# A change to a kernel

A Trainium2 kernel in Tile for eight cores. Each change is traced through the code before it is run; then its result is given, and at the end why.

## The inputs

From the reference program:

~~~python
kernel_name = 'mk_decoder_postln_d1_seqx_r4_eae3f8'
~~~

The reference program's inputs, by name, type and shape, before any split over the cores:

~~~text
x: bfloat16 [64, 128, 256]
ctx_768: bfloat16 [64, 128, 192]
L0_attn_time_decay: bfloat16 [256]
L0_attn_time_first: bfloat16 [256]
L0_attn_Wk: bfloat16 [256, 256]
L0_attn_Wv: bfloat16 [256, 256]
L0_attn_Wr: bfloat16 [256, 256]
L0_attn_Wo: bfloat16 [256, 256]
L0_attn_ln_gamma: bfloat16 [256]
L0_attn_ln_beta: bfloat16 [256]
L0_xattn_Wq: bfloat16 [256, 512]
L0_xattn_Wk: bfloat16 [192, 512]
L0_xattn_Wv: bfloat16 [192, 512]
L0_xattn_Wout: bfloat16 [512, 256]
L0_xattn_bout: bfloat16 [256]
L0_ffn_group_centroids: bfloat16 [8, 256]
L0_ffn_expert_centroids: bfloat16 [32, 256]
L0_ffn_bias: bfloat16 [32]
L0_ffn_wg: bfloat16 [32, 256, 512]
L0_ffn_wu: bfloat16 [32, 256, 512]
L0_ffn_wd: bfloat16 [32, 512, 256]
L0_ffn_sg: bfloat16 [256, 512]
L0_ffn_su: bfloat16 [256, 512]
L0_ffn_sd: bfloat16 [512, 256]
~~~

## The kernel

This version passes the check below. Parts that the changes do not touch are left out, as marked.

~~~python
import numpy as np
import concourse.bass as bass
import concourse.tile as tile
from concourse import mybir
from concourse.masks import make_identity
F32 = mybir.dt.float32
BF = mybir.dt.bfloat16
I32 = mybir.dt.int32
ALU = mybir.AluOpType
ACT = mybir.ActivationFunctionType
AX = mybir.AxisListType
NT = 8
D = 256
E = 32
CAP = 1280
LCAP = 1024
MAIN = 256
ROW = 132
OOB = 1 << 20
def input_shard_spec():
    return {}
def kernel(tc, ins, outs):
    nc = tc.nc
    out = outs[0]
    pid_sp = nc.sync.partition_id()
    pid_v = nc.vector.partition_id()
    xbuf = nc.dram_tensor("xbuf_rows", [E * LCAP, ROW], F32)
    ybuf = nc.dram_tensor("ybuf_rows", [NT * 128 * 4, D], BF)
    with tc.sbuf_pool(name="const", bufs=1) as cp, \
         tc.sbuf_pool(name="wring", bufs=1) as wp, \
         tc.psum_pool(name="psT", bufs=2) as psT, \
         tc.psum_pool(name="psM", bufs=4) as psM, \
         tc.psum_pool(name="psR", bufs=2) as psR:
        with tc.sbuf_pool(name='pha1', bufs=1) as ap, tc.sbuf_pool(name='pha2', bufs=2) as sp:
            x_sb = ap.tile([128, NT, D], BF, name="x_sb")
            xv = ins["x"].rearrange("(i c) t d -> c t i d", c=8)
            for h in range(2):
                nc.sync.dma_start(out=x_sb[:, 4 * h:4 * h + 4, :], in_=xv[bass.ds(pid_sp, 1), :, 4 * h:4 * h + 4, :])
            watt = {}
            for n in ("Wk", "Wv", "Wr", "Wo"):
                watt[n] = ap.tile([128, 2, D], BF, name="raw" + n)
                nc.scalar.dma_start(out=watt[n][:], in_=ins["L0_attn_" + n].rearrange("(db p) c -> p db c", p=128))
            vecs = {}
            for n, k in (("td", "L0_attn_time_decay"), ("tf", "L0_attn_time_first"), ("gam", "L0_attn_ln_gamma"), ("bet", "L0_attn_ln_beta")):
                t = ap.tile([128, 2], BF, name=n + "b")
                nc.scalar.dma_start(out=t[:], in_=ins[k].rearrange("(db p) -> p db", p=128), allow_slow_non_contiguous=True)
                vecs[n] = t
            ctx_sb = ap.tile([128, NT, 192], BF, name="ctx_sb")
            cv = ins["ctx_768"].rearrange("(i c) t d -> c t i d", c=8)
            nc.sync.dma_start(out=ctx_sb[:], in_=cv[bass.ds(pid_sp, 1)])
            wq = ap.tile([128, 2, 512], BF, name="wq")
            nc.sync.dma_start(out=wq[:], in_=ins["L0_xattn_Wq"].rearrange("(kb p) h -> p kb h", p=128))
            wkx = ap.tile([128, 2, 512], BF, name="wkx")
            wvx = ap.tile([128, 2, 512], BF, name="wvx")
# ... lines 55 to 57 left out
            wout = ap.tile([128, 4, D], BF, name="wout")
            nc.sync.dma_start(out=wout[:], in_=ins["L0_xattn_Wout"].rearrange("(kb p) h -> p kb h", p=128))
            bout = ap.tile([1, D], BF, name="bout")
            nc.sync.dma_start(out=bout[:], in_=ins["L0_xattn_bout"].rearrange("(o d) -> o d", o=1))
            cen = ap.tile([40, D], BF, name="cen")
            nc.sync.dma_start(out=cen[0:8, :], in_=ins["L0_ffn_group_centroids"][:, :])
            nc.sync.dma_start(out=cen[8:40, :], in_=ins["L0_ffn_expert_centroids"][:, :])
            ebias_b = ap.tile([128, E], BF, name="ebias_b")
            nc.sync.dma_start(out=ebias_b[:], in_=ins["L0_ffn_bias"].rearrange("(o d) -> o d", o=1).to_broadcast([128, E]))
            sg = cp.tile([128, 2, 512], BF, name="sg")
            su = cp.tile([128, 2, 512], BF, name="su")
            sd = cp.tile([128, 4, D], BF, name="sd")
# ... lines 70 to 72 left out
            nhalf = cp.tile([128, 8], F32, name="nhalf")
            nc.vector.memset(nhalf[:], -0.5)
            identb = cp.tile([128, 128], BF, name="identb")
            make_identity(nc, identb[:])
            identf = ap.tile([128, 128], F32, name="identf")
            make_identity(nc, identf[:])
            ut = ap.tile([128, 128], BF, name="ut")
# ... lines 80 to 82 left out
            ones128 = ap.tile([128, 128], BF, name="ones128")
            nc.vector.memset(ones128[:], 1.0)
            onesrow = ap.tile([1, 128], BF, name="onesrow")
            nc.vector.memset(onesrow[:], 1.0)
            ebase = ap.tile([128, E], F32, name="ebase")
            nc.gpsimd.iota(ebase[:], pattern=[[LCAP, E]], base=0, channel_multiplier=0, allow_small_or_imprecise_dtypes=True)
            dest = ap.tile([128, NT, 4], F32, name="dest")
            nc.gpsimd.iota(dest[:], pattern=[[512, NT], [1, 4]], base=0, channel_multiplier=4, allow_small_or_imprecise_dtypes=True)
            rowid = ap.tile([128, 8], F32, name="rowid")
            nc.gpsimd.iota(rowid[:], pattern=[[128, 8]], base=0, channel_multiplier=1, allow_small_or_imprecise_dtypes=True)
            zrow = ap.tile([128, 1056], F32, name="zrow")
            nc.vector.memset(zrow[:], 0.0)
            ebias = ap.tile([128, E], F32, name="ebias")
            nc.vector.tensor_copy(ebias[:], ebias_b[:])
            gamf = ap.tile([128, 2], F32, name="gamf")
            betf = ap.tile([128, 2], F32, name="betf")
            nc.vector.tensor_copy(gamf[:], vecs["gam"][:])
            nc.vector.tensor_copy(betf[:], vecs["bet"][:])
            tdf = ap.tile([128, 2], F32, name="tdf")
            tfh = ap.tile([128, 2], F32, name="tfh")
            nc.scalar.activation(tdf[:], vecs["td"][:], ACT.Tanh, scale=0.5)
            nc.vector.tensor_scalar(tdf[:], tdf[:], 0.5, 0.5, ALU.mult, ALU.add)
            nc.scalar.activation(tfh[:], vecs["tf"][:], ACT.Tanh, scale=0.5)
            nc.vector.tensor_scalar(tfh[:], tfh[:], 0.25, 0.25, ALU.mult, ALU.add)
            epsv = cp.tile([128, 2], F32, name="epsv")
            nc.vector.memset(epsv[:, 0:1], 1e-5)
            nc.vector.memset(epsv[:, 1:2], 1e-37)
            selh = ap.tile([8, 8, 128], BF, name="selh")
# ... lines 111 to 113 left out
            zcol = ap.tile([128, 128], F32, name="zcol")
            nc.vector.memset(zcol[:], 0.0)
            Ed = ap.tile([128, 2, 128], F32, name="Ed")
            Fd = ap.tile([128, 2, 128], F32, name="Fd")
            for db in range(2):
                nc.vector.tensor_tensor_scan(Ed[:, db, :], tdf[:, db:db + 1].to_broadcast([128, 128]), zcol[:], 0.5, ALU.mult, ALU.add)
                nc.vector.tensor_scalar(Fd[:, db, :], Ed[:, db, :], -1.0, tfh[:, db:db + 1], ALU.mult, ALU.add)
            reset = ap.tile([128, 4, 128], F32, name="reset")
            nc.vector.memset(reset[:], 1.0)
            nc.vector.memset(reset[:, :, 0:1], 0.0)
            yz = ybuf[:, :].rearrange("(q p r) d -> q p (r d)", p=128, r=8)
            xz = xbuf[:, :].rearrange("(e q p r) w -> q p e (r w)", e=E, p=128, q=LCAP // MAIN)
            for e in range(0, E, 4):
                nc.sync.dma_start(out=xz[0][:, e:e + 4], in_=zrow[:].rearrange("p (e w) -> p e w", e=4))
            for q in range(4):
                nc.sync.dma_start(out=yz[q], in_=zrow[:, 0:1024].bitcast(BF))
            wT = {}
            for n in ("Wk", "Wv", "Wr", "Wo"):
                wT[n] = ap.tile([128, 2, D], BF, name=n + "T")
                pt = psT.tile([128, 2, D], BF, name="tr")
                for cb in range(2):
                    for db in range(2):
                        nc.tensor.transpose(pt[:, cb, db * 128:(db + 1) * 128], watt[n][:, db, cb * 128:(cb + 1) * 128], identb[:])
                nc.any.tensor_copy(wT[n][:], pt[:])
            cenf = ap.tile([40, D], F32, name="cenf")
            cjunk = ap.tile([40, D], F32, name="cjunk")
            css = ap.tile([40, 1], F32, name="css")
# ... lines 141 to 145 left out
            cT = ap.tile([128, 2, 40], F32, name="cT")
            pc = psR.tile([128, 2, 40], F32, name="rt")
# ... lines 148 to 150 left out
            x1 = cp.tile([128, NT, D], F32, name="x1")
            x2 = cp.tile([128, NT, D], F32, name="x2")
            x2Tb = cp.tile([128, 2, NT * 128], BF, name="x2Tb")
            v_all = ap.tile([128, NT, 8, 65], BF, name="v_all")
            nc.gpsimd.memset(v_all[:, :, :, 64:65], 1.0)
            selacc = ap.tile([128, NT + 1, E], BF, name="selacc")
            nc.vector.memset(selacc[:, 0, :], 0.0)
            cnt_sb = ap.tile([128, NT], F32, name="cnt_sb")
            nc.vector.memset(cnt_sb[:], 0.0)
            scatters = []
            def ln_stats(src, n, tag):
                st = sp.tile([128, n, 6], F32, name=tag + "st")
                mv = sp.tile([128, n, 2], F32, name=tag + "mv")
                for j in range(n):
                    nc.vector.bn_stats(st[:, j, :], src[j])
                    nc.vector.bn_aggr(mv[:, j, :], st[:, j, :])
                rs = sp.tile([128, n], F32, name=tag + "rs")
                nc.vector.tensor_scalar(rs[:], mv[:, :, 1], 1e-5, None, ALU.add)
                nc.gpsimd.tensor_tensor(rs[:], rs[:], nhalf[:, 0:n], ALU.pow)
                return mv, rs
            def stage1(g):
                tl = list(range(4 * g, 4 * g + 4))
                xn = sp.tile([128, 4, D], BF, name="xn")
                mv, rs = ln_stats([x_sb[:, i, :] for i in tl], 4, "l1")
                for j, i in enumerate(tl):
                    nc.vector.tensor_scalar(xn[:, j, :], x_sb[:, i, :], mv[:, j, 0:1], rs[:, j:j + 1], ALU.subtract, ALU.mult)
                xnT = sp.tile([128, 2, 512], BF, name="xnT")
                pt = psT.tile([128, 2, 512], BF, name="tr")
                for cb in range(2):
                    for j in range(4):
                        nc.tensor.transpose(pt[:, cb, j * 128:(j + 1) * 128], xn[:, j, cb * 128:(cb + 1) * 128], identb[:])
                    nc.scalar.activation(xnT[:, cb, :], pt[:, cb, :], ACT.Identity, scale=gamf[:, cb:cb + 1], bias=betf[:, cb:cb + 1])
                oT = sp.tile([128, 2, 512], BF, name="oT")
                for db in range(2):
                    ps = {}
                    for n in ("Wk", "Wv", "Wr"):
                        ps[n] = psM.tile([128, 512], F32, name="mm")
                        for cb in range(2):
                            nc.tensor.matmul(ps[n][:], wT[n][:, cb, db * 128:(db + 1) * 128], xnT[:, cb, :], start=cb == 0, stop=cb == 1)
                    th = sp.tile([128, 512], F32, name="th")
                    nc.scalar.activation(th[:], ps["Wr"][:], ACT.Tanh, scale=0.5)
                    ksb = sp.tile([128, 512], F32, name="ksb")
                    nc.scalar.copy(ksb[:], ps["Wk"][:])
                    kv = sp.tile([128, 4, 128], F32, name="kv")
                    nc.vector.tensor_tensor(kv[:].rearrange("p a b -> p (a b)"), ksb[:], ps["Wv"][:], ALU.mult)
                    m1 = sp.tile([128, 4, 128], F32, name="m1")
                    nc.vector.tensor_tensor(m1[:], kv[:], Ed[:, db:db + 1, :].to_broadcast([128, 4, 128]), ALU.mult)
                    m2 = sp.tile([128, 4, 128], F32, name="m2")
                    nc.gpsimd.tensor_tensor(m2[:], kv[:], Fd[:, db:db + 1, :].to_broadcast([128, 4, 128]), ALU.mult)
                    S = sp.tile([128, 512], F32, name="S")
                    nc.vector.tensor_tensor_scan(S[:], reset[:].rearrange("p a b -> p (a b)"), m1[:].rearrange("p a b -> p (a b)"), 0.0, ALU.mult, ALU.add)
                    nc.vector.tensor_tensor(S[:], S[:], m2[:].rearrange("p a b -> p (a b)"), ALU.add)
                    nc.vector.scalar_tensor_tensor(oT[:, db, :], th[:], 1.0, S[:], ALU.add, ALU.mult)
                for j, i in enumerate(tl):
                    pa = psM.tile([128, D], F32, name="mm")
                    for cb in range(2):
                        nc.tensor.matmul(pa[:], oT[:, cb, j * 128:(j + 1) * 128], wT["Wo"][:, cb, :], start=cb == 0, stop=cb == 1)
                    nc.vector.tensor_tensor(x1[:, i, :], pa[:], x_sb[:, i, :], ALU.add)
                mv, rs = ln_stats([x1[:, i, :] for i in tl], 4, "l2")
                nb = sp.tile([128, 4], F32, name="l2nb")
                nc.vector.scalar_tensor_tensor(nb[:], mv[:, :, 0], -1.0, rs[:], ALU.mult, ALU.mult)
                x1b = sp.tile([128, 4, D], BF, name="x1b")
                for j, i in enumerate(tl):
                    nc.scalar.activation(x1b[:, j, :], x1[:, i, :], ACT.Identity, scale=rs[:, j:j + 1], bias=nb[:, j:j + 1])
                return x1b, rs
            def proj_kv(g):
                tl = list(range(4 * g, 4 * g + 4))
                cxT = sp.tile([128, 2, 512], BF, name="cxT")
                pt = psT.tile([128, 2, 512], BF, name="tr")
                for j, i in enumerate(tl):
                    nc.tensor.transpose(pt[:, 0, j * 128:(j + 1) * 128], ctx_sb[:, i, 0:128], identb[:])
                    nc.tensor.transpose(pt[0:64, 1, j * 128:(j + 1) * 128], ctx_sb[:, i, 128:192], identb[:])
                nc.vector.tensor_copy(cxT[:, 0, :], pt[:, 0, :])
                nc.vector.tensor_copy(cxT[0:64, 1, :], pt[0:64, 1, :])
                kT = sp.tile([128, 4, 512], BF, name="kT")
                for hb in range(4):
                    pk = psM.tile([128, 512], F32, name="mm")
                    nc.tensor.matmul(pk[:], wkx[:, 0, hb * 128:(hb + 1) * 128], cxT[:, 0, :], start=True, stop=False)
                    nc.tensor.matmul(pk[:], wkx[0:64, 1, hb * 128:(hb + 1) * 128], cxT[0:64, 1, :], start=False, stop=True)
                    nc.scalar.copy(kT[:, hb, :], pk[:])
                for j, i in enumerate(tl):
                    js = slice(j * 128, (j + 1) * 128)
                    pv = psM.tile([128, 512], F32, name="mm")
                    nc.tensor.matmul(pv[:], cxT[:, 0, js], wvx[:, 0, :], start=True, stop=False)
                    nc.tensor.matmul(pv[:], cxT[0:64, 1, js], wvx[0:64, 1, :], start=False, stop=True)
                    nc.scalar.copy(v_all[:, i, :, 0:64], pv[:].rearrange("p (h d) -> p h d", h=8))
                return kT
            def proj_q(x1b):
                x1T = sp.tile([128, 2, 512], BF, name="x1T")
                pt = psT.tile([128, 2, 512], BF, name="tr")
                for cb in range(2):
                    for j in range(4):
                        nc.tensor.transpose(pt[:, cb, j * 128:(j + 1) * 128], x1b[:, j, cb * 128:(cb + 1) * 128], identb[:])
                nc.vector.tensor_copy(x1T[:], pt[:])
                qT = sp.tile([128, 4, 512], BF, name="qT")
                for hb in range(4):
                    pq = psM.tile([128, 512], F32, name="mm")
                    for cb in range(2):
                        nc.tensor.matmul(pq[:], wq[:, cb, hb * 128:(hb + 1) * 128], x1T[:, cb, :], start=cb == 0, stop=cb == 1)
                    nc.scalar.mul(qT[:, hb, :], pq[:], 0.125)
                return qT
# ... lines 252 to 254 left out
            for g in range(2):
# ... lines 256 to 261 left out
                for j, i in enumerate(tl):
                    js = slice(j * 128, (j + 1) * 128)
                    nmx = sp.tile([128, 2, 4], BF, name="nmx")
                    for par in range(2):
                        s = psM.tile([128, 4, 128], F32, name="mm")
# ... lines 267 to 270 left out
                    pm = psT.tile([8, 128], BF, name="tr")
                    nc.tensor.transpose(pm[:], nmx[:].rearrange("p a b -> p (a b)"), identb[:])
                    nmT = sp.tile([8, 128], BF, name="nmT")
                    nc.vector.tensor_copy(nmT[:], pm[:])
                    pT = sp.tile([128, 2, 4, 128], BF, name="pT")
                    for par in range(2):
                        s = psM.tile([128, 4, 128], F32, name="mm")
# ... lines 278 to 282 left out
                    ob = sp.tile([128, 8, 64], BF, name="ob")
                    rl = sp.tile([128, 8], F32, name="rl")
                    for hf in range(2):
                        po = psM.tile([128, 4, 65], F32, name="mm")
# ... lines 287 to 292 left out
                    pt = psT.tile([128, 4, 128], BF, name="tr")
# ... lines 294 to 296 left out
                    aT = sp.tile([128, 4, 128], BF, name="aT")
                    nc.scalar.copy(aT[:], pt[:])
                    pa = psM.tile([128, D], F32, name="mm")
# ... lines 300 to 302 left out
                    x2p = sp.tile([128, D], F32, name="x2p")
                    nc.vector.scalar_tensor_tensor(x2p[:], x1[:, i, :], rs1[:, j:j + 1], pa[:], ALU.mult, ALU.add)
                    st = sp.tile([128, 6], F32, name="l3st")
                    mv = sp.tile([128, 2], F32, name="l3mv")
                    nc.vector.bn_stats(st[:], x2p[:])
                    nc.vector.bn_aggr(mv[:], st[:])
                    vp = sp.tile([128, 2], F32, name="vp")
                    nc.vector.tensor_tensor(vp[:], mv[:, 1:2].to_broadcast([128, 2]), epsv[:], ALU.add)
                    rp = sp.tile([128, 2], F32, name="rp")
                    nc.gpsimd.tensor_tensor(rp[:], vp[:], nhalf[:, 0:2], ALU.pow)
                    nb = sp.tile([128, 1], F32, name="l3nb")
                    nc.vector.scalar_tensor_tensor(nb[:], mv[:, 0:1], -1.0, rp[:, 0:1], ALU.mult, ALU.mult)
                    nc.scalar.activation(x2[:, i, :], x2p[:], ACT.Identity, scale=rp[:, 0:1], bias=nb[:])
                    rows = sp.tile([128, 4, ROW], F32, name="rows")
# ... lines 317 to 319 left out
                    rinv = sp.tile([128, 1], F32, name="rinv")
                    nc.vector.scalar_tensor_tensor(rinv[:], vp[:, 0:1], rp[:, 0:1], rp[:, 1:2], ALU.mult, ALU.mult)
                    nc.vector.tensor_scalar(rinv[:], rinv[:], 1.0 / 16.0, 1e12, ALU.mult, ALU.min)
                    rt = psR.tile([128, 512], F32, name="rt")
# ... lines 324 to 326 left out
                    xTf = sp.tile([128, 2, 128], F32, name="xTf")
# ... lines 328 to 332 left out
                    gsc = sp.tile([128, 8], F32, name="gsc")
                    nc.vector.tensor_copy(gsc[:], pr[:, 0:8])
                    g8 = sp.tile([128, 8], F32, name="g8")
                    nc.vector.max(g8[:], gsc[:])
                    gpen = sp.tile([128, 8], F32, name="gpen")
                    nc.vector.tensor_scalar(gpen[:], gsc[:], g8[:, 3:4], -1e9, ALU.is_lt, ALU.mult)
                    es = sp.tile([128, E], F32, name="es")
# ... lines 340 to 342 left out
                    t8 = sp.tile([128, 8], F32, name="t8")
                    nc.vector.max(t8[:], es[:])
                    nt0 = sp.tile([128, 1], F32, name="nt0")
                    nc.vector.tensor_scalar(nt0[:], t8[:, 0:1], -1.0, None, ALU.mult)
                    ge = sp.tile([128, 4], F32, name="ge")
                    gs = sp.tile([128, 1], F32, name="gs")
                    nc.scalar.activation(ge[:], t8[:, 0:4], ACT.Exp, bias=nt0[:], accum_out=gs[:])
                    nc.vector.reciprocal(gs[:], gs[:])
                    sel = sp.tile([128, E], BF, name="sel")
# ... lines 352 to 359 left out
                    t1 = sp.tile([128, E], F32, name="t1")
                    nc.vector.tensor_tensor(t1[:], pp, ebase[:], ALU.add)
                    oh = sp.tile([128, 4, E], F32, name="oh")
# ... lines 363 to 365 left out
                    slf = sp.tile([128, 4], F32, name="slf")
                    nc.vector.tensor_reduce(slf[:], oh[:], AX.X, ALU.add)
                    sli = sp.tile([128, 4], I32, name="sli")
# ... lines 369 to 380 left out
            cnt_all = ap.tile([128, 8, NT], F32, name="cnt_all")
# ... lines 382 to 385 left out
            cn = ap.tile([32, NT, 8], F32, name="cn")
            nc.vector.tensor_copy(cn[:], cnt_all[0:32].rearrange("p c i -> p i c"))
            pre = ap.tile([32, 64], F32, name="pre")
            one32 = ap.tile([32, 128], F32, name="one32")
# ... lines 390 to 392 left out
            lo = ap.tile([32, 64], F32, name="lo")
            nc.vector.tensor_tensor(lo[:], pre[:], cnf, ALU.subtract)
            nc.vector.tensor_scalar(lo[:], lo[:], float(CAP), None, ALU.min)
            kept = ap.tile([32, 8, NT], F32, name="kept")
            nc.vector.scalar_tensor_tensor(kept[:].rearrange("p c i -> p i c"), pre[:].rearrange("p (i c) -> p i c", c=8), float(CAP),
                                           lo[:].rearrange("p (i c) -> p i c", c=8), ALU.min, ALU.subtract)
            nk = ap.tile([32, 1], F32, name="nk")
            nc.vector.tensor_reduce(nk[:], kept[:, bass.ds(pid_v, 1), :], AX.XY, ALU.add)
            nkb = ap.tile([32, 128], F32, name="nkb")
            nc.vector.tensor_scalar(nkb[:], one32[:], nk[:], None, ALU.mult)
            pn = psR.tile([128, E], F32, name="rt")
            nc.tensor.matmul(pn[:], nkb[:], identf[0:32, 0:32], start=True, stop=True)
            nbc = ap.tile([128, E], F32, name="nbc")
            nc.vector.tensor_copy(nbc[:], pn[:])
            pen = cp.tile([128, E, 8], F32, name="pen")
            nc.vector.tensor_tensor(pen[:], rowid[:].unsqueeze(1).to_broadcast([128, E, 8]),
                                    nbc[:].unsqueeze(2).to_broadcast([128, E, 8]), ALU.is_ge)
            mxf = ap.tile([128, 1], F32, name="mxf")
            nc.vector.tensor_reduce(mxf[:], nbc[:], AX.X, ALU.max)
            mxi = cp.tile([128, 1], I32, name="mxi")
            nc.vector.tensor_copy(mxi[:], mxf[:])
        with tc.sbuf_pool(name='phc', bufs=2) as sp, tc.sbuf_pool(name='phc1', bufs=1) as lp:
            xs = x1
            for g in range(2):
                hT = sp.tile([128, 4, 512], BF, name="shT")
                for hb in range(4):
                    pg = psM.tile([128, 512], F32, name="mm")
                    pu = psM.tile([128, 512], F32, name="mm")
                    for kb in range(2):
                        nc.tensor.matmul(pg[:], sg[:, kb, hb * 128:(hb + 1) * 128], x2Tb[:, kb, g * 512:(g + 1) * 512], start=kb == 0, stop=kb == 1)
                    for kb in range(2):
                        nc.tensor.matmul(pu[:], su[:, kb, hb * 128:(hb + 1) * 128], x2Tb[:, kb, g * 512:(g + 1) * 512], start=kb == 0, stop=kb == 1)
                    sl = sp.tile([128, 512], BF, name="silu")
                    nc.scalar.activation(sl[:], pg[:], ACT.Silu)
                    nc.vector.tensor_tensor(hT[:, hb, :], sl[:], pu[:], ALU.mult)
                for j in range(4):
                    i = 4 * g + j
                    py = psR.tile([128, D], F32, name="rt")
                    for hb in range(4):
                        nc.tensor.matmul(py[:], hT[:, hb, j * 128:(j + 1) * 128], sd[:, hb, :], start=hb == 0, stop=hb == 3)
                    nc.vector.tensor_tensor(xs[:, i, :], py[:], x2[:, i, :], ALU.add)
            yscat = []
            def expert_rows(xr, wg, wu, wd, pen_ap, nck):
                n = nck * 128
                pt = psT.tile([128, 2, n], BF, name="tr")
                xb = xr[:].rearrange("p c w -> p (c w)").bitcast(BF).rearrange("p (c w) -> p c w", c=nck)
                for c in range(nck):
                    for kb in range(2):
                        nc.tensor.transpose(pt[:, kb, c * 128:(c + 1) * 128], xb[:, c, kb * 128:(kb + 1) * 128], identb[:])
                xT = sp.tile([128, 2, n], BF, name="xT")
                nc.vector.tensor_copy(xT[:], pt[:])
                hT = sp.tile([128, 4, n], BF, name="hT")
                for h2 in range(2):
                    pg = psM.tile([128, 2, n], F32, name="mm")
                    pu = psM.tile([128, 2, n], F32, name="mm")
                    for p_, w_ in ((pg, wg), (pu, wu)):
                        for q in range(2):
                            hb = 2 * h2 + q
                            for kb in range(2):
                                nc.tensor.matmul(p_[:, q, :], w_[:, kb, hb * 128:(hb + 1) * 128], xT[:, kb, :], start=kb == 0, stop=kb == 1)
                    sl = sp.tile([128, 2, n], BF, name="silu")
                    nc.scalar.activation(sl[:], pg[:], ACT.Silu)
                    nc.vector.tensor_tensor(hT[:, 2 * h2:2 * h2 + 2, :], sl[:], pu[:], ALU.mult)
                rfx = xr
                di = sp.tile([128, nck], I32, name="di")
                nc.vector.scalar_tensor_tensor(di[:], pen_ap, float(OOB), rfx[:, :, 128], ALU.mult, ALU.add)
                for c in range(nck):
                    py = psR.tile([128, D], F32, name="rt")
                    for hb in range(4):
                        nc.tensor.matmul(py[:], hT[:, hb, c * 128:(c + 1) * 128], wd[:, hb, :], start=hb == 0, stop=hb == 3)
                    ysb = sp.tile([128, D], BF, name="ysb", bufs=4)
                    nc.scalar.activation(ysb[:], py[:], ACT.Copy, scale=rfx[:, c, 129:130])
                    s = nc.gpsimd.indirect_dma_start(
                        out=ybuf[:, :], out_offset=bass.IndirectOffsetOnAxis(ap=di[:, c:c + 1], axis=0),
                        in_=ysb[:], in_offset=None, bounds_check=NT * 512 - 1, oob_is_err=False)
                    for o in yscat:
                        tc.declare_no_dep(s.ins, o.ins, reason="rows never share a destination")
                    yscat.append(s)
            wgd = ins["L0_ffn_wg"].rearrange("e (kb p) h -> p e kb h", p=128)
            wud = ins["L0_ffn_wu"].rearrange("e (kb p) h -> p e kb h", p=128)
            wdd = ins["L0_ffn_wd"].rearrange("e (kb p) h -> p e kb h", p=128)
            for e in range(E):
                wg = wp.tile([128, 2, 512], BF, name="wg", bufs=6)
                wu = wp.tile([128, 2, 512], BF, name="wu", bufs=6)
                wd = wp.tile([128, 4, D], BF, name="wd", bufs=6)
                nc.sync.dma_start(out=wg[:], in_=wgd[:, e])
                nc.sync.dma_start(out=wu[:], in_=wud[:, e])
                nc.sync.dma_start(out=wd[:], in_=wdd[:, e])
                xr = sp.tile([128, MAIN // 128, ROW], F32, name="xr", bufs=4)
                nc.scalar.dma_start(out=xr[:], in_=xbuf[e * LCAP:e * LCAP + MAIN, :].rearrange("(c p) w -> p c w", p=128))
                expert_rows(xr, wg, wu, wd, pen[:, e, 0:MAIN // 128], MAIN // 128)
            mx = nc.values_load(mxi[0:1, 0:1], min_val=0, max_val=LCAP)
            with tc.If(mx > MAIN):
                with tc.For_i(0, E, 1) as ei:
                    wg = sp.tile([128, 2, 512], BF, name="fwg", bufs=1)
                    wu = sp.tile([128, 2, 512], BF, name="fwu", bufs=1)
                    wd = sp.tile([128, 4, D], BF, name="fwd", bufs=1)
                    nc.sync.dma_start(out=wg[:], in_=wgd[:, bass.ds(ei, 1)].rearrange("p o k h -> p (o k) h"))
                    nc.sync.dma_start(out=wu[:], in_=wud[:, bass.ds(ei, 1)].rearrange("p o k h -> p (o k) h"))
                    nc.sync.dma_start(out=wd[:], in_=wdd[:, bass.ds(ei, 1)].rearrange("p o k h -> p (o k) h"))
                    penf = sp.tile([128, 8], F32, name="penf", bufs=1)
                    nc.vector.tensor_copy(penf[:], pen[:, bass.ds(ei, 1), :].rearrange("p o c -> p (o c)"))
                    for c in range(MAIN // 128, LCAP // 128):
                        xr = sp.tile([128, 1, ROW], F32, name="fxr", bufs=1)
                        nc.sync.dma_start(out=xr[:, 0, :], in_=xbuf[bass.ds(ei * LCAP + c * 128, 128), :])
                        expert_rows(xr, wg, wu, wd, penf[:, c:c + 1], 1)
            yv = ybuf[:, :].rearrange("(i p k) d -> i p (k d)", p=128, k=4)
            fin = lp.tile([128, NT, D], BF, name="fin")
            every = lp.tile([128, 8, NT, D], BF, name="every")
            for i in range(NT):
                yb = sp.tile([128, 4, D], BF, name="yb", bufs=4)
                nc.sync.dma_start(out=yb[:].rearrange("p k d -> p (k d)"), in_=yv[i])
                pf = psM.tile([128, D], F32, name="mm")
                for k in range(4):
                    nc.tensor.matmul(pf[:], identb[:], yb[:, k, :], start=k == 0, stop=k == 3)
                nc.vector.tensor_tensor(xs[:, i, :], pf[:], xs[:, i, :], ALU.add)
                mv, rs = ln_stats([xs[:, i, :]], 1, "l4")
                nc.vector.tensor_scalar(fin[:, i, :], xs[:, i, :], mv[:, 0, 0:1], rs[:, 0:1], ALU.subtract, ALU.mult)
            with tc.collective(replica_groups=[list(range(8))], shared_outs=[every[:]], sems=1) as cc:
                (recv,) = cc.sems
                cc.remote_dma_broadcast_einops(every[:].rearrange("p r i d -> p r (i d)"), fin[:].rearrange("p i d -> p (i d)"),
                                               remote_sem=recv, repeat="R p f -> S p R f")
                cc.wait_inc(recv, 16, acquire=[every[:]])
            ov = out.rearrange("(i r) t d -> t r i d", r=8)
            for r in range(8):
                eng = nc.sync if r % 2 == 0 else nc.scalar
                eng.dma_start(out=ov[:, r], in_=every[:, r])
~~~

## The check

Each version is built for the chip and then run in the instruction-level simulator with its race detector on. The run must end, and the outputs must be finite and agree with the reference within bounds. A version can fail by a data race, a semaphore race, a deadlock, NaN or inf, wrong values, a read of memory that it has not written, or a refusal by the build. The simulator fills memory that was never written with NaN and refuses most reads of bytes that still belong to an earlier tile. Tile gives a tile its slot at its first write; tiles of one tag take their slots in the order in which the code first writes them, while other ready work may be reordered; a deadlock over slots is found when the kernel is built. The race detector takes semaphore waits and drains, with what follows from them, as order. Queue order serves between TensorE's matmuls and transposes, except in the row-tile case below; on another engine it does not order a compute instruction's write after an earlier compute instruction's read, whatever the distance. It also counts as data races, when nothing orders them, two engines on one PSUM bank and 32-partition quadrant, reads included; two matmuls from different row tiles of one tiling mode into one bank and quadrant; and two Pool instructions in which different Q7 cores both read or both write the same 16 partitions, the cores being counted from each operand's start partition. A wait on an engine's compute instruction covers its earlier compute instructions. Most reads of SBUF or PSUM bytes last written under another tensor's name are refused, padding included.

## Change 1, to the kernel above

~~~diff
--- before.py
+++ after.py
@@ -17,6 +17,8 @@
 MAIN = 256
 ROW = 132
 OOB = 1 << 20
+NP = 5
+ENG = mybir.EngineType
 def input_shard_spec():
     return {}
 def kernel(tc, ins, outs):
@@ -31,6 +33,18 @@
          tc.psum_pool(name="psT", bufs=2) as psT, \
          tc.psum_pool(name="psM", bufs=4) as psM, \
          tc.psum_pool(name="psR", bufs=2) as psR:
+        wgd = ins["L0_ffn_wg"].rearrange("e (kb p) h -> p e kb h", p=128)
+        wud = ins["L0_ffn_wu"].rearrange("e (kb p) h -> p e kb h", p=128)
+        wdd = ins["L0_ffn_wd"].rearrange("e (kb p) h -> p e kb h", p=128)
+        def load_pair(pool, j):
+            wg = pool.tile([128, 2, 2, 512], BF, name="wg", bufs=NP)
+            wu = pool.tile([128, 2, 2, 512], BF, name="wu", bufs=NP)
+            wd = pool.tile([128, 2, 4, D], BF, name="wd", bufs=NP)
+            nc.sync.dma_start(out=wg[:], in_=wgd[:, 2 * j:2 * j + 2])
+            nc.sync.dma_start(out=wu[:], in_=wud[:, 2 * j:2 * j + 2])
+            nc.sync.dma_start(out=wd[:], in_=wdd[:, 2 * j:2 * j + 2])
+            return wg, wu, wd
+        wpairs = []
         with tc.sbuf_pool(name='pha1', bufs=1) as ap, tc.sbuf_pool(name='pha2', bufs=2) as sp:
             x_sb = ap.tile([128, NT, D], BF, name="x_sb")
             xv = ins["x"].rearrange("(i c) t d -> c t i d", c=8)
@@ -90,7 +104,7 @@
             nc.gpsimd.iota(dest[:], pattern=[[512, NT], [1, 4]], base=0, channel_multiplier=4, allow_small_or_imprecise_dtypes=True)
             rowid = ap.tile([128, 8], F32, name="rowid")
             nc.gpsimd.iota(rowid[:], pattern=[[128, 8]], base=0, channel_multiplier=1, allow_small_or_imprecise_dtypes=True)
-            zrow = ap.tile([128, 1056], F32, name="zrow")
+            zrow = ap.tile([128, 264], F32, name="zrow")
             nc.vector.memset(zrow[:], 0.0)
             ebias = ap.tile([128, E], F32, name="ebias")
             nc.vector.tensor_copy(ebias[:], ebias_b[:])
@@ -124,9 +138,11 @@
             yz = ybuf[:, :].rearrange("(q p r) d -> q p (r d)", p=128, r=8)
             xz = xbuf[:, :].rearrange("(e q p r) w -> q p e (r w)", e=E, p=128, q=LCAP // MAIN)
             for e in range(0, E, 4):
-                nc.sync.dma_start(out=xz[0][:, e:e + 4], in_=zrow[:].rearrange("p (e w) -> p e w", e=4))
+                nc.sync.dma_start(out=xz[0][:, e:e + 4], in_=zrow[:].unsqueeze(1).to_broadcast([128, 4, 264]))
             for q in range(4):
-                nc.sync.dma_start(out=yz[q], in_=zrow[:, 0:1024].bitcast(BF))
+                nc.sync.dma_start(out=yz[q].rearrange("p (r d) -> p r d", r=4), in_=zrow[:, 0:256].bitcast(BF).unsqueeze(1).to_broadcast([128, 4, 512]))
+            for j in range(NP):
+                wpairs.append(load_pair(wp, j))
             wT = {}
             for n in ("Wk", "Wv", "Wr", "Wo"):
                 wT[n] = ap.tile([128, 2, D], BF, name=n + "T")
@@ -170,24 +186,24 @@
                 return mv, rs
             def stage1(g):
                 tl = list(range(4 * g, 4 * g + 4))
-                xn = sp.tile([128, 4, D], BF, name="xn")
+                xn = sp.tile([128, 4, D], BF, name="xn", bufs=1)
                 mv, rs = ln_stats([x_sb[:, i, :] for i in tl], 4, "l1")
                 for j, i in enumerate(tl):
                     nc.vector.tensor_scalar(xn[:, j, :], x_sb[:, i, :], mv[:, j, 0:1], rs[:, j:j + 1], ALU.subtract, ALU.mult)
-                xnT = sp.tile([128, 2, 512], BF, name="xnT")
+                xnT = sp.tile([128, 2, 512], BF, name="xnT", bufs=1)
                 pt = psT.tile([128, 2, 512], BF, name="tr")
                 for cb in range(2):
                     for j in range(4):
                         nc.tensor.transpose(pt[:, cb, j * 128:(j + 1) * 128], xn[:, j, cb * 128:(cb + 1) * 128], identb[:])
                     nc.scalar.activation(xnT[:, cb, :], pt[:, cb, :], ACT.Identity, scale=gamf[:, cb:cb + 1], bias=betf[:, cb:cb + 1])
-                oT = sp.tile([128, 2, 512], BF, name="oT")
+                oT = sp.tile([128, 2, 512], BF, name="oT", bufs=1)
                 for db in range(2):
                     ps = {}
                     for n in ("Wk", "Wv", "Wr"):
                         ps[n] = psM.tile([128, 512], F32, name="mm")
                         for cb in range(2):
                             nc.tensor.matmul(ps[n][:], wT[n][:, cb, db * 128:(db + 1) * 128], xnT[:, cb, :], start=cb == 0, stop=cb == 1)
-                    th = sp.tile([128, 512], F32, name="th")
+                    th = sp.tile([128, 512], BF, name="th")
                     nc.scalar.activation(th[:], ps["Wr"][:], ACT.Tanh, scale=0.5)
                     ksb = sp.tile([128, 512], F32, name="ksb")
                     nc.scalar.copy(ksb[:], ps["Wk"][:])
@@ -209,13 +225,13 @@
                 mv, rs = ln_stats([x1[:, i, :] for i in tl], 4, "l2")
                 nb = sp.tile([128, 4], F32, name="l2nb")
                 nc.vector.scalar_tensor_tensor(nb[:], mv[:, :, 0], -1.0, rs[:], ALU.mult, ALU.mult)
-                x1b = sp.tile([128, 4, D], BF, name="x1b")
+                x1b = sp.tile([128, 4, D], BF, name="x1b", bufs=1)
                 for j, i in enumerate(tl):
                     nc.scalar.activation(x1b[:, j, :], x1[:, i, :], ACT.Identity, scale=rs[:, j:j + 1], bias=nb[:, j:j + 1])
                 return x1b, rs
             def proj_kv(g):
                 tl = list(range(4 * g, 4 * g + 4))
-                cxT = sp.tile([128, 2, 512], BF, name="cxT")
+                cxT = sp.tile([128, 2, 512], BF, name="cxT", bufs=1)
                 pt = psT.tile([128, 2, 512], BF, name="tr")
                 for j, i in enumerate(tl):
                     nc.tensor.transpose(pt[:, 0, j * 128:(j + 1) * 128], ctx_sb[:, i, 0:128], identb[:])
@@ -236,7 +252,7 @@
                     nc.scalar.copy(v_all[:, i, :, 0:64], pv[:].rearrange("p (h d) -> p h d", h=8))
                 return kT
             def proj_q(x1b):
-                x1T = sp.tile([128, 2, 512], BF, name="x1T")
+                x1T = sp.tile([128, 2, 512], BF, name="x1T", bufs=1)
                 pt = psT.tile([128, 2, 512], BF, name="tr")
                 for cb in range(2):
                     for j in range(4):
@@ -407,11 +423,19 @@
             pen = cp.tile([128, E, 8], F32, name="pen")
             nc.vector.tensor_tensor(pen[:], rowid[:].unsqueeze(1).to_broadcast([128, E, 8]),
                                     nbc[:].unsqueeze(2).to_broadcast([128, E, 8]), ALU.is_ge)
+            nf = ap.tile([128, 2, E], F32, name="nf")
+            nc.vector.tensor_scalar(nf[:, 0, :], nbc[:], 1.0, float(MAIN), ALU.max, ALU.min)
+            nc.vector.tensor_scalar(nf[:, 1, :], nbc[:], 128.0, float(D - 1), ALU.is_gt, ALU.mult)
+            nc.vector.tensor_scalar(nf[:, 1, :], nf[:, 1, :], 1.0, None, ALU.add)
+            nint = cp.tile([128, 2, E], I32, name="nint")
+            nc.vector.tensor_copy(nint[:], nf[:])
             mxf = ap.tile([128, 1], F32, name="mxf")
             nc.vector.tensor_reduce(mxf[:], nbc[:], AX.X, ALU.max)
             mxi = cp.tile([128, 1], I32, name="mxi")
             nc.vector.tensor_copy(mxi[:], mxf[:])
         with tc.sbuf_pool(name='phc', bufs=2) as sp, tc.sbuf_pool(name='phc1', bufs=1) as lp:
+            wp2_cm = tc.sbuf_pool(name='wring2', bufs=1)
+            wp2 = wp2_cm.__enter__()
             xs = x1
             for g in range(2):
                 hT = sp.tile([128, 4, 512], BF, name="shT")
@@ -432,6 +456,77 @@
                         nc.tensor.matmul(py[:], hT[:, hb, j * 128:(j + 1) * 128], sd[:, hb, :], start=hb == 0, stop=hb == 3)
                     nc.vector.tensor_tensor(xs[:, i, :], py[:], x2[:, i, :], ALU.add)
             yscat = []
+            hTs, sls, ysbs = [], [], []
+            for q in range(3):
+                hTs.append(lp.tile([128, 4, MAIN], BF, name="hT%d" % q))
+                nc.gpsimd.memset(hTs[q][:], 0.0)
+                ysbs.append(lp.tile([128, 2, D], BF, name="ysb%d" % q))
+                nc.gpsimd.memset(ysbs[q][:], 0.0)
+                sls.append([])
+                for h2 in range(2):
+                    sls[q].append(lp.tile([128, 2, MAIN], BF, name="sl%d%d" % (q, h2)))
+                    nc.gpsimd.memset(sls[q][h2][:], 0.0)
+            def set_shapes(b):
+                for eng, et in ((nc.tensor, ENG.PE), (nc.scalar, ENG.Activation), (nc.vector, ENG.DVE)):
+                    for w in range(2):
+                        if w == 1 and et == ENG.DVE:
+                            continue
+                        _, vals = nc.values_load_multi_w_load_instructions(
+                            nint[0:1, w, 4 * b:4 * b + 4], engines=[et], min_val=1, max_val=MAIN, skip_runtime_bounds_check_because="clamped on the vector engine")
+                        base = 16 * w + 4 * (b % 4)
+                        regs = [eng.shape_register(base + q) for q in range(4)]
+                        if w == 0 and et != ENG.PE:
+                            eng.move_shape(regs, [[(1, v), (MAIN, 2), (1, 1), (1, 1)] for v in vals])
+                        else:
+                            eng.move_shape(regs, [[(1, v), (1, 1), (1, 1), (1, 1)] for v in vals])
+            def sr(eng, e, w):
+                return eng.shape_register(16 * w + e % 16)
+            def scatter_rows(src, idx):
+                s = nc.gpsimd.indirect_dma_start(
+                    out=ybuf[:, :], out_offset=bass.IndirectOffsetOnAxis(ap=idx, axis=0),
+                    in_=src, in_offset=None, bounds_check=NT * 512 - 1, oob_is_err=False)
+                for o in yscat:
+                    tc.declare_no_dep(s.ins, o.ins, reason="rows never share a destination")
+                yscat.append(s)
+            def expert_main(e, xr, wg, wu, wd):
+                pt = psT.tile([128, 2, MAIN], BF, name="tr")
+                xb = xr.rearrange("p c w -> p (c w)").bitcast(BF).rearrange("p (c w) -> p c w", c=2)
+                for c in range(2):
+                    for kb in range(2):
+                        nc.tensor.transpose(pt[:, kb, c * 128:(c + 1) * 128], xb[:, c, kb * 128:(kb + 1) * 128], identb[:])
+                xT = sp.tile([128, 2, MAIN], BF, name="xT")
+                vr = sr(nc.vector, e, 0)
+                nc.vector.tensor_copy(xT[:].shape_from_register(vr), pt[:].shape_from_register(vr))
+                hT = hTs[e % 3]
+                tr, ar = sr(nc.tensor, e, 0), sr(nc.scalar, e, 0)
+                for h2 in range(2):
+                    pg = psM.tile([128, 2, MAIN], F32, name="mm")
+                    pu = psM.tile([128, 2, MAIN], F32, name="mm")
+                    for p_, w_ in ((pg, wg), (pu, wu)):
+                        for q in range(2):
+                            hb = 2 * h2 + q
+                            for kb in range(2):
+                                nc.tensor.matmul(p_[:, q, :].shape_from_register(tr), w_[:, kb, hb * 128:(hb + 1) * 128],
+                                                 xT[:, kb, :].shape_from_register(tr), start=kb == 0, stop=kb == 1)
+                    sl = sls[e % 3][h2]
+                    nc.scalar.activation(sl[:].shape_from_register(ar), pg[:].shape_from_register(ar), ACT.Silu)
+                    nc.vector.tensor_tensor(hT[:, 2 * h2:2 * h2 + 2, :], sl[:], pu[:], ALU.mult)
+                di = sp.tile([128, 2], I32, name="di")
+                nc.vector.scalar_tensor_tensor(di[:], pen[:, e, 0:2], float(OOB), xr[:, :, 128], ALU.mult, ALU.add)
+                ysb = ysbs[e % 3]
+                py = psR.tile([128, 2, D], F32, name="rt")
+                tr, ar = sr(nc.tensor, e, 1), sr(nc.scalar, e, 1)
+                for c in range(2):
+                    for hb in range(4):
+                        o_, w_ = py[:, c, :], wd[:, hb, :]
+                        if c == 1:
+                            o_, w_ = o_.shape_from_register(tr), w_.shape_from_register(tr)
+                        nc.tensor.matmul(o_, hT[:, hb, c * 128:(c + 1) * 128], w_, start=hb == 0, stop=hb == 3)
+                    o_, i_ = ysb[:, c, :], py[:, c, :]
+                    if c == 1:
+                        o_, i_ = o_.shape_from_register(ar), i_.shape_from_register(ar)
+                    nc.scalar.activation(o_, i_, ACT.Copy, scale=xr[:, c, 129:130])
+                    scatter_rows(ysb[:, c, :], di[:, c:c + 1])
             def expert_rows(xr, wg, wu, wd, pen_ap, nck):
                 n = nck * 128
                 pt = psT.tile([128, 2, n], BF, name="tr")
@@ -439,9 +534,9 @@
                 for c in range(nck):
                     for kb in range(2):
                         nc.tensor.transpose(pt[:, kb, c * 128:(c + 1) * 128], xb[:, c, kb * 128:(kb + 1) * 128], identb[:])
-                xT = sp.tile([128, 2, n], BF, name="xT")
+                xT = sp.tile([128, 2, n], BF, name="fxT")
                 nc.vector.tensor_copy(xT[:], pt[:])
-                hT = sp.tile([128, 4, n], BF, name="hT")
+                hT = sp.tile([128, 4, n], BF, name="fhT")
                 for h2 in range(2):
                     pg = psM.tile([128, 2, n], F32, name="mm")
                     pu = psM.tile([128, 2, n], F32, name="mm")
@@ -450,37 +545,33 @@
                             hb = 2 * h2 + q
                             for kb in range(2):
                                 nc.tensor.matmul(p_[:, q, :], w_[:, kb, hb * 128:(hb + 1) * 128], xT[:, kb, :], start=kb == 0, stop=kb == 1)
-                    sl = sp.tile([128, 2, n], BF, name="silu")
+                    sl = sp.tile([128, 2, n], BF, name="fsilu")
                     nc.scalar.activation(sl[:], pg[:], ACT.Silu)
                     nc.vector.tensor_tensor(hT[:, 2 * h2:2 * h2 + 2, :], sl[:], pu[:], ALU.mult)
                 rfx = xr
-                di = sp.tile([128, nck], I32, name="di")
+                di = sp.tile([128, nck], I32, name="fdi")
                 nc.vector.scalar_tensor_tensor(di[:], pen_ap, float(OOB), rfx[:, :, 128], ALU.mult, ALU.add)
                 for c in range(nck):
                     py = psR.tile([128, D], F32, name="rt")
                     for hb in range(4):
                         nc.tensor.matmul(py[:], hT[:, hb, c * 128:(c + 1) * 128], wd[:, hb, :], start=hb == 0, stop=hb == 3)
-                    ysb = sp.tile([128, D], BF, name="ysb", bufs=4)
+                    ysb = sp.tile([128, D], BF, name="fysb")
                     nc.scalar.activation(ysb[:], py[:], ACT.Copy, scale=rfx[:, c, 129:130])
-                    s = nc.gpsimd.indirect_dma_start(
-                        out=ybuf[:, :], out_offset=bass.IndirectOffsetOnAxis(ap=di[:, c:c + 1], axis=0),
-                        in_=ysb[:], in_offset=None, bounds_check=NT * 512 - 1, oob_is_err=False)
-                    for o in yscat:
-                        tc.declare_no_dep(s.ins, o.ins, reason="rows never share a destination")
-                    yscat.append(s)
-            wgd = ins["L0_ffn_wg"].rearrange("e (kb p) h -> p e kb h", p=128)
-            wud = ins["L0_ffn_wu"].rearrange("e (kb p) h -> p e kb h", p=128)
-            wdd = ins["L0_ffn_wd"].rearrange("e (kb p) h -> p e kb h", p=128)
-            for e in range(E):
-                wg = wp.tile([128, 2, 512], BF, name="wg", bufs=6)
-                wu = wp.tile([128, 2, 512], BF, name="wu", bufs=6)
-                wd = wp.tile([128, 4, D], BF, name="wd", bufs=6)
-                nc.sync.dma_start(out=wg[:], in_=wgd[:, e])
-                nc.sync.dma_start(out=wu[:], in_=wud[:, e])
-                nc.sync.dma_start(out=wd[:], in_=wdd[:, e])
-                xr = sp.tile([128, MAIN // 128, ROW], F32, name="xr", bufs=4)
-                nc.scalar.dma_start(out=xr[:], in_=xbuf[e * LCAP:e * LCAP + MAIN, :].rearrange("(c p) w -> p c w", p=128))
-                expert_rows(xr, wg, wu, wd, pen[:, e, 0:MAIN // 128], MAIN // 128)
+                    scatter_rows(ysb[:], di[:, c:c + 1])
+            for j in range(NP, 2 * NP):
+                wpairs.append(load_pair(wp2, j))
+            xrv = xbuf[:, :].rearrange("(e r) w -> e r w", e=E)
+            for j in range(E // 2):
+                if j % 2 == 0:
+                    set_shapes(j // 2)
+                    xr = sp.tile([128, 4, 2, ROW], F32, name="xr", bufs=3)
+                    for q in range(4):
+                        nc.sync.dma_start(out=xr[:, q], in_=xrv[2 * j + q, 0:MAIN, :].rearrange("(c p) w -> p c w", p=128))
+                if j >= 2 * NP:
+                    wpairs.append(load_pair(wp if (j // NP) % 2 == 0 else wp2, j))
+                wg, wu, wd = wpairs[j]
+                for q in range(2):
+                    expert_main(2 * j + q, xr[:, 2 * (j % 2) + q], wg[:, q], wu[:, q], wd[:, q])
             mx = nc.values_load(mxi[0:1, 0:1], min_val=0, max_val=LCAP)
             with tc.If(mx > MAIN):
                 with tc.For_i(0, E, 1) as ei:
@@ -497,8 +588,11 @@
                         nc.sync.dma_start(out=xr[:, 0, :], in_=xbuf[bass.ds(ei * LCAP + c * 128, 128), :])
                         expert_rows(xr, wg, wu, wd, penf[:, c:c + 1], 1)
             yv = ybuf[:, :].rearrange("(i p k) d -> i p (k d)", p=128, k=4)
-            fin = lp.tile([128, NT, D], BF, name="fin")
-            every = lp.tile([128, 8, NT, D], BF, name="every")
+            wp2_cm.__exit__(None, None, None)
+            tp_cm = tc.sbuf_pool(name='tail', bufs=1)
+            tp = tp_cm.__enter__()
+            fin = tp.tile([128, NT, D], BF, name="fin")
+            every = tp.tile([128, 8, NT, D], BF, name="every")
             for i in range(NT):
                 yb = sp.tile([128, 4, D], BF, name="yb", bufs=4)
                 nc.sync.dma_start(out=yb[:].rearrange("p k d -> p (k d)"), in_=yv[i])
@@ -517,3 +611,4 @@
             for r in range(8):
                 eng = nc.sync if r % 2 == 0 else nc.scalar
                 eng.dma_start(out=ov[:, r], in_=every[:, r])
+            tp_cm.__exit__(None, None, None)
~~~

### Trace

1. The diff in order.
 - `NP = 5` and `ENG` are added. The weight views move to the top, and `load_pair` makes `wg`/`wu`/`wd` pair tiles with `bufs=NP`.
 - `zrow` shrinks to 264 columns, and the zero fills of `xbuf` and `ybuf` read it through broadcasts. Five pairs are loaded into `wring` early.
 - `xn`, `xnT`, `oT`, `x1b`, `cxT` and `x1T` go to `bufs=1`; `th` becomes BF.
 - `nf` and `nint` [128, 2, 32] are made from `nbc`.
 - Pool `wring2` is opened. `hT0..2`, `ysb0..2` and `sl00..21` are set to zero by Pool memsets.
 - `set_shapes` loads shape registers on PE, Activation and DVE. `expert_main` uses them on `pt`, `xT`, `pg`, `pu`, `sl`, `wd`, `py` and `ysb`.
 - `expert_rows` gets new tags `fxT`, `fhT`, `fsilu`, `fdi`, `fysb`. The main loop takes experts in pairs and `xr` in groups of four.
 - `fin` and `every` move to pool `tail`, opened after `wring2` closes.

2. Zero fills. The `xz[0]` slice for four experts is [128, 4, 2*132 = 264]; the source is 264 columns repeated four times, so shapes match. A `yz[q]` row holds 8*256 = 2048 BF. As r=4 it is 4 x 512, and the source is 256 F32 = 512 BF, repeated 4 times. Only the source repeats, never the destination. Both close.

3. The `bufs=1` tags. Does a group-1 tile wait on something that itself waits for group 1? `xn` of g=1 needs the g=0 transposes finished, which depend only on earlier work. `x1b` of g=1 needs `proj_q` of g=0. The call lines 256 to 261 are left out, so their exact order cannot be read. `x1b` is returned and handed to `proj_q`. The printed lines show no cycle.

4. `th` as BF: the `scalar_tensor_tensor` reads a BF and an F32 operand, both in SBUF. BF rounding adds relative error near 2^-9 to a value whose output `oT` is BF anyway. Small.

5. Space in the last phase, in bytes per partition. Const: `sg`, `su`, `sd` 6144; `x1`, `x2` 16384; `x2Tb` 4096; `identb` 256; `pen` 1024; `nint` 256; `nhalf`, `epsv`, `mxi` 96; sum 28256. `wring`: (4096*3)*5 = 61440. phc: `shT` 8192, `silu` 2048, `xT` 2048, `di` 64, `fxT` 1024, `fhT` 2048, `fsilu` 1024, `fdi` 64, `fysb` 1024, `xr` 4224*3 = 12672, `fwg`/`fwu`/`fwd` 6144, `penf` 32, `fxr` 544, `yb` 8192, l4 statistics 192; sum 45312. phc1: `hT` 6144, `ysb` 3072, `sl` 6144 = 15360. `wring2`: 61440. Total 211808. The Trainium skill's SBUF page gives about 208 KiB usable, so roughly 1,000 bytes remain. The first phase cannot be totalled, with lines left out: the ring adds 24576, and the reductions give back 3168 + 12288 + 2048.

6. Pool nesting: `wring2` opens last and exits before `tail` opens, so the stack order holds. `tail` needs 4096 + 32768 = 36864, under the 61440 freed. `fin` and `every` wait for readers of `wring2` through the tile releases.

7. Weight ring. Pairs 0 to 4 are in `wp`, 5 to 9 in `wp2`. At j=10, 10//5 = 2 is even: `wp`, slot of pair 0, whose readers were written at j=0. At j=15, 15//5 = 3: `wp2`, slot of pair 5, read at j=5. No cycle.

8. `xr` groups: j=0 loads experts 0..3 into q=0..3. j=1 uses `xr[:, 2]` and `xr[:, 3]` for experts 2 and 3. j=15 uses the group from j=14, experts 28..31. Indices agree.

9. Shape register numbers. For b=0, w=0 gives 0..3 and w=1 gives 16..19. b=3 gives 12..15 and 28..31; b=4 returns to 0..3. `sr(e, w)` takes `16*w + e % 16`: expert 16 uses register 0, loaded by b=4. DVE skips w=1 and never uses it. `nint` row 0 is clamped to 1..256; row 1 is 1 or 256. The values agree.

10. Shapes. DVE and Activation w=0 are `[(1, v), (256, 2)]`, matching the [2, 256] view. PE w=0 is `[(1, v)]`, matching one `q` row. Take an expert with v=100. `xT` receives columns 0..99 of each kb, and the matmuls read exactly those. `pg` and `pu` each receive columns 0..99 of each q.

11. Does everything downstream keep to those columns? The Silu does: `sl[:].shape_from_register(ar), pg[:].shape_from_register(ar)`. Columns 100..255 of `sl` hold the memset zeros or an earlier expert's values in the same tile `sls[e % 3]`. The next line is `nc.vector.tensor_tensor(hT[:, 2 * h2:2 * h2 + 2, :], sl[:], pu[:], ALU.mult)`. It has no shape register, so it reads all 2 x 256 columns of `pu`.

12. Who writes `pu` columns 100..255 before that read? `pu` is a fresh `psM.tile` with tag `mm`. Its only writers are the four matmuls with `p_[:, q, :].shape_from_register(tr)`. The start matmul clears status bits over the bank but not data, as the Trainium skill's PSUM page says. No memset touches `pu`. So those bytes still belong to an earlier `mm` tile such as the shared expert's `pg` or `pu`. The memset of `sl` makes the product zero in value while the stale bytes are finite, but does not make the bytes owned by `pu`.

13. Could v be 256 for every expert, closing this? A core has 8*128 = 1024 tokens with four choices each, 4096 picks over 32 experts, 128 on average. All 32 at v=256 would need at least 8192 picks. So some expert on every core has v below 256, and the partial write is certain.

14. The rest of `expert_main`. With v at most 128, `py[:, 1]` gets one column, and the copy reads one column into `ysb` column 0; the rest of `ysb` was memset, and its indices are out of bounds by `pen`, so those rows are skipped. `hT` is fully written. Stale `sl` values of expert e-3 give garbage only in columns beyond v, whose rows are also penalised. Values are therefore safe; ownership is not.

15. Weighing. The full-width read of `pu` is met on every schedule, at the latest at the first expert with fewer than 256 rows. Space is tight in step 5 but sums below the limit. The call order in step 3 is hidden. The forecast is a refused read of PSUM bytes that the current tile never wrote. What could save it is only a coarser account of register-shaped writes.

Verdict before the run: it reads memory that it has not written, or goes out of bounds (chance of passing: 22 in 100).

### Result

The version read memory that it had not written, or went out of bounds.

~~~text
concourse.bass_interp.WorkerFailure: Worker process crashed during simulation: 1 (exit code 1), 2 (exit code 1), 3 (exit code 1), 4 (exit code 1), 5 (exit code 1), 6 (exit code 1), 7 (exit code 1), 8 (exit code 1)
Worker 1 raised RuntimeError: Attempt to read data for psum tensor mm_2126 (id: 163) accessed memory that's potentially conflicting with
- mm_1950 (line 444, id: 154)
(The other workers' errors are in this exception's `raised`, and on stderr.)
~~~

## Trying a fix

Steps 11 and 12 found this fault: line 444 is the shared expert's `pu`; `mm_2126` is likely expert 0's `pu`. The builder takes no shape register on `in1`, so the full-width multiply stays, and a memset must give `pu` every column before the matmuls.

~~~diff
--- before.py
+++ after.py
@@ -503,4 +503,5 @@
                     pg = psM.tile([128, 2, MAIN], F32, name="mm")
                     pu = psM.tile([128, 2, MAIN], F32, name="mm")
+                    nc.vector.memset(pu[:], 0.0)
                     for p_, w_ in ((pg, wg), (pu, wu)):
                         for q in range(2):
~~~

After the memset all 512 columns of `pu` are its own; the start matmuls overwrite v columns per row and the rest stay zero, so the product there is zero. Tile orders memset, matmuls and multiply. `pu` now takes its slot ahead of `pg`, but each of the four slots is freed by earlier work. The remaining risk is a second fault in code the first run never reached. Chance of passing: 77 in 100.

The patched version passed the check.

The run confirms that a full write of `pu` before its matmuls cures the fault for the check, with slots and space holding; it was not run on a chip. No printed run or page supports what the try says of a shape register on `in1`, and the memset is one way to own the columns, not a "must". The patch keeps every part of the change. It adds 64 Vector writes, two for each of the 32 experts, and the matmuls into each `pu` wait for its own.

## Why change 1 failed

The deciding rule is the check's: most reads of bytes last written under another tensor's name are refused, this full-width read of `pu` among them. Finite values there, or a product that nobody uses, do not lift it. Before the change the matmuls into `pu` ran over all `n` = 256 columns of each row, so the same full-width multiply read only bytes of its own tile.

By the code a chip is not harmed (not run). Each `hT` column feeds one output row, and rows past the count get `OOB` through `pen` and are skipped by the scatter.

On a chip. Only the checker objects to this; by the code and the pages no harm to the result on a chip follows (not run).

The trace in hindsight. Steps 11 to 13 decided it, by setting the register-shaped matmuls against the full-width `pu[:]` and counting 4096 picks against the 8192 needed. At least one statement is false of the failing version. Step 12: "The memset of `sl` makes the product zero in value" holds only until an earlier expert of the same `sl` tile (e-3, e-6 and so on) has written more columns than v there; step 11 had allowed those values and step 14 states them. In the patched version `pu` itself is zero in those columns.

The space sum recounts to 211808 bytes, roughly 1,000 under the usable 212,800 or so. Step 3 rested on left-out lines. The patched version keeps the `bufs=1` tags, the ring and all pools and passes, so the doubts on call order and space are settled for the build and simulator. Step 15's doubt about coarser accounting is answered by the refusal.

To carry over. When a change limits a write by a shape register, compare every later reader's extent with the written one; to pass this check, most full-width reads of a fresh tile need every byte of it written under that tile's name first, or the read narrowed to what was written.
